# A change to a kernel

A Trainium2 kernel in raw Bass. Each change is traced through the code before it is run; then its result is given, and at the end why.

## The inputs

From the reference program:

~~~python
kernel_name = 'mk_xattn_ffn_d1_seqx_r8_220e33'
~~~

The reference program's inputs, by name, type and shape:

~~~text
x: float32 [8, 256, 256]
ctx_2048: float32 [8, 64, 256]
L0_xattn_Wq: float32 [256, 256]
L0_xattn_bq: float32 [256]
L0_xattn_Wkv: float32 [256, 512]
L0_xattn_bkv: float32 [512]
L0_xattn_Wp: float32 [256, 256]
L0_xattn_bp: float32 [256]
L0_ffn_router_w: float32 [8, 256]
L0_ffn_wg: float32 [8, 256, 256]
L0_ffn_wu: float32 [8, 256, 256]
L0_ffn_wd: float32 [8, 256, 256]
~~~

## The kernel

This version passes the check below. Parts that the changes do not touch are left out, as marked.

~~~python
import concourse.bass as bass
from concourse import mybir
from contextlib import ExitStack
import math
class Signal:
    def __init__(self, sem, per_tile):
        self.sem, self.per_tile = sem, per_tile
    def value(self, tile, nth):
        register, offset = tile
        fixed = self.per_tile * offset + nth
        return fixed if register is None else register * self.per_tile + fixed
def cross_attention_moe(nc, x, ctx_t, wq, wkv, wp, biases, router, w_experts, out):
    fp32, bf16, fp16 = mybir.dt.float32, mybir.dt.bfloat16, mybir.dt.float16
    u8, u16, i32 = mybir.dt.uint8, mybir.dt.uint16, mybir.dt.int32
    ALU = mybir.AluOpType
    ACT = mybir.ActivationFunctionType
    AX = mybir.AxisListType
    P = 128
    TOKENS, D = x.shape
    KEYS = ctx_t.shape[1]
    EXPERTS = router.shape[2]
    HEADS = 16
    HD = D // HEADS
    DC = D // P
    KC = KEYS // P
    TILES = TOKENS // P
    PAIRS = HEADS // 2
    PARTS = 3
    BIAS_ROWS = 65
    SLOT = 64
    ROWS = PARTS * HD
    RING = 4
    LAG = 2
    ABS_SPLIT = 5
    ABS_COUNTS = (2, 2, 2, 1, 1, 1)
    WP_AT = 6
    W_FROM, W_EACH = 6, 2
    MAGIC = 1.5 * 2.0 ** 23
    LEVELS = 255.0
    OFFSET = 1024.0
    LN_EPS = 1e-5
    Q_EPS = 1e-5
    S_EPS = 1e-8
# ... lines 44 to 46 left out
    with ctx:
        def sb(name, shape, dt):
            return ctx.enter_context(nc.sbuf_tensor(name, shape, dt))
        def pb(name, shape, dt):
            return ctx.enter_context(nc.psum_tensor(name, shape, dt))
        def sem(name):
            return ctx.enter_context(nc.semaphore(name))
        def signal(name, per_tile=1):
            return Signal(sem(name), per_tile)
# ... lines 56 to 68 left out
        gu_w = sb("gu_w", [P, DC, EXPERTS, 2, D], bf16)
        dn_w = sb("dn_w", [P, DC, EXPERTS, D], bf16)
        w_abs = sb("w_abs", [P, 3, EXPERTS], fp32)
        w_scratch = sb("w_scratch", [P, DC, D], bf16)
        w_step = sb("w_step", [P, 3, EXPERTS], fp32)
        w_inv = sb("w_inv", [P, 3, EXPERTS], fp32)
        tab = sb("tab", [P, 2, EXPERTS], fp32)
        tab_t = sb("tab_t", [P, EXPERTS], fp32)
        ident = sb("ident", [P, P], fp32)
        ident_b = sb("ident_b", [P, P], bf16)
        ones = sb("ones", [P, P], fp32)
        minus_off = sb("minus_off", [P, P], fp16)
        V_half = sb("V_half", [P, KC // 2, D], fp16)
        V_sum = sb("V_sum", [P, D], fp16)
        minus_half = sb("minus_half", [P, 1], fp32)
        eps = sb("eps", [P, 1], fp32)
        minus_magic = sb("minus_magic", [P, 1], fp32)
# ... lines 86 to 90 left out
        V = sb("V", [P, KC, D], fp16)
# ... lines 92 to 98 left out
        k_rep = sb("k_rep", [P, KC, HEADS, SLOT], bf16)
# ... lines 100 to 123 left out
        probs = sb("probs", [P, RING, 2, KEYS], fp16)
        probsT = sb("probsT", [P, RING, 2 * KC, P], fp16)
# ... lines 126 to 134 left out
        ln2 = sb("ln2", [P, D], fp32)
# ... lines 136 to 138 left out
        a_inv = sb("a_inv", [P, 1], fp32)
        a_m = sb("a_m", [P, D], fp32)
        a_q = sb("a_q", [P, D], bf16)
        aT = sb("aT", [P, DC, P], bf16)
# ... lines 143 to 151 left out
        maskT = sb("maskT", [P, 2, EXPERTS, P], bf16)
        am = sb("am", [P, DC, EXPERTS, P], bf16)
        g_relu = sb("g_relu", [P, D], fp32)
        g_square = sb("g_square", [P, D], fp32)
# ... lines 156 to 159 left out
        h_mul = sb("h_mul", [P, 1], fp32)
        y_scale = sb("y_scale", [P, 2, 1], fp32)
        h_m = sb("h_m", [P, D], fp32)
        h_q = sb("h_q", [P, D], bf16)
        hT = sb("hT", [P, DC, P], bf16)
        hm = sb("hm", [P, DC, EXPERTS, P], bf16)
        y = sb("y", [P, 2, D], fp32)
        scores = [pb(f"scores{i}", [P, 2, KEYS], fp32) for i in range(2)]
        heads_out = pb("heads_out", [P, 2 * D], fp32)
        front = pb("front", [P, 2 * D], fp32)
        back = pb("back", [P, 2 * D], fp32)
        ffn = pb("ffn", [P, 2 * D], fp32)
        front_b = front[:, :].bitcast(bf16).rearrange("p (n q) -> p n q", q=P)
        back_b = back[:, :].bitcast(bf16).rearrange("p (n q) -> p n q", q=P)
        k_psum_v = scores[0][:, :, :].rearrange("p a (b n) -> p (a b) n", n=D)
        got_bias = sem("got_bias")
        got_kv = sem("got_kv")
        got_wq = sem("got_wq")
        got_wp = sem("got_wp")
        got_router = sem("got_router")
        got_experts = [sem(f"got_experts{e}") for e in range(EXPERTS)]
# ... lines 181 to 234 left out
        exp_done = signal("exp_done", HEADS)
        probsT_done = [signal(f"probsT_done{i}", 16 * PAIRS // RING) for i in range(RING)]
        pv_done = signal("pv_done", PAIRS)
# ... lines 238 to 251 left out
        a_chain = signal("a_chain", 3)
        a_m_done = signal("a_m_done")
        a_q_done = signal("a_q_done")
        l_chain = signal("l_chain", 3)
        mask_done = signal("mask_done")
# ... lines 257 to 260 left out
        aT_done = signal("aT_done", 16)
        maskT_psum = signal("maskT_psum")
        maskT_done = signal("maskT_done")
        am_done = signal("am_done", DC)
        gu_psum = signal("gu_psum")
        relu_done = signal("relu_done")
        square_done = signal("square_done")
        h_done = signal("h_done")
        h_chain = signal("h_chain", 4)
        y_scale_done = signal("y_scale_done")
        h_m_done = signal("h_m_done")
        h_q_done = signal("h_q_done")
        hT_done = signal("hT_done", 16)
        last_hT_psum = sem("last_hT_psum")
        hm_done = signal("hm_done", DC)
        y_psum = signal("y_psum")
        y_done = signal("y_done")
        KV, QP = slice(0, 2 * D), slice(2 * D, 4 * D)
        key_banks = [a[:, :].bitcast(bf16).rearrange("p (n q) -> p n q", q=P) for a in (back, ffn, heads_out, back)]
        def shift(tile, by):
            return tile[0], tile[1] + by
        def number(tile):
            return tile[1] if tile[0] is None else None
        def exists(tile):
            return tile[0] is not None or 0 <= tile[1] < TILES
        def unit(tile, pair):
            return shift(tile, pair // PAIRS), pair % PAIRS
        def after(eng, what, tile, nth=None):
            if not exists(tile):
                return
            eng.wait_ge(what.sem, what.value(tile, what.per_tile if nth is None else nth))
        def tile_slot(tile, slots):
            return tile[1] % slots
        def parity(tile):
            return tile[1] % 2
        LOOP_FROM, LOOP_TO, LOOP_BY = 4, TILES - 4, 4
        def run(eng, body):
            for t in range(LOOP_FROM):
                body((None, t))
            with eng.Fori(0, (LOOP_TO - LOOP_FROM) // LOOP_BY) as turn:
                for i in range(LOOP_BY):
                    body((turn * LOOP_BY, LOOP_FROM + i))
            for t in range(LOOP_TO, TILES):
                body((None, t))
# ... lines 305 to 307 left out
        FOURTH_LAST, THIRD_LAST, NEXT_LAST, LAST = ((None, TILES - 4), (None, TILES - 3), (None, TILES - 2),
                                                    (None, TILES - 1))
        def gate_bank(t):
            if number(t) in (TILES - 2, TILES - 1):
                return scores[0][:, parity(t), :]
            return ffn[:, :]
        def mask_bank(t):
            return front_b if number(t) in (TILES - 2, TILES - 1) else back_b
        def x2_slot(t):
            return tile_slot(t, 4)
        def arrived(eng, sems, t):
            p = parity(t)
            fixed = 8 * (t[1] - p) + 16
            eng.wait_ge(sems[p], fixed if t[0] is None else t[0] * 8 + fixed)
        def by_head(a):
            return a.rearrange("p (h d) -> p h d", d=HD)
        @block.sync
        def _(sp):
            def rows(v, t):
                return v[t[1]] if t[0] is None else v[t[0] + t[1]]
            def load(into, done, t):
                sp.dma_start(into[:, parity(t), :], rows(x_v, t)).then_inc(done[parity(t)], 16)
            sp.dma_start(bias_row[:, :], biases.broadcast_to([BIAS_ROWS, 4 * D])).then_inc(got_bias, 16)
            load(x_ln, x_ln_in, (None, 0))
# ... lines 332 to 346 left out
            def turn_probs(t, pair):
# ... lines 348 to 350 left out
                sp.dma_start_transpose(probsT[:, pair % RING, :, :],
                                       probs[:, pair % RING, :, :].rearrange("p a k -> p (a k)")) \
                    .then_inc(probsT_done[pair % RING].sem, 16)
            def store(t):
                sp_after(y_done, t)
                sp.dma_start(rows(out_v, t), y[:, parity(t), :]).then_inc(y_out[parity(t)], 16)
            def turn_input(t):
                sp_after(a_q_done, t)
                sp_after(am_done, shift(t, -1))
                sp.dma_start_transpose(aT[:, :, :], a_q[:, :]).then_inc(aT_done.sem, 16)
            def turn_hidden(t):
                sp_after(h_q_done, t)
                sp_after(hm_done, shift(t, -1))
                sp.dma_start_transpose(hT[:, :, :], h_q[:, :]).then_inc(hT_done.sem, 16)
            def tile_work(t):
                ahead, ahead2, ahead3 = shift(t, 1), shift(t, 2), shift(t, 3)
                back1, ffn1, ffn2, ffn3 = shift(t, -1), shift(t, -2), shift(t, -3), shift(t, -4)
                for u in range(PAIRS):
                    if exists(t):
                        turn_probs(t, u)
                    if u == 1 and exists(ffn2):
                        turn_hidden(ffn2)
                    if u == 3 and exists(ffn3):
                        store(ffn3)
                    if u == 4 and exists(ahead3):
                        sp_after(ln1_done, ahead)
                        load(x_ln, x_ln_in, ahead3)
                    if u == 6 and exists(ahead) and number(t) != 0:
                        sp_after(x2_done, back1)
                        load(x_res, x_res_in, ahead)
                    if u == 7 and exists(back1):
                        turn_input(back1)
            run(sp, tile_work)
            turn_hidden(THIRD_LAST)
            store(FOURTH_LAST)
            turn_input(LAST)
            turn_hidden(NEXT_LAST)
            store(THIRD_LAST)
            store(NEXT_LAST)
            store(LAST)
            for i in range(2):
                sp.wait_ge(y_out[i], 16 * (TILES // 2 + 1))
        def raw(n):
            return w_raw[:, :, n // 3, n % 3, :]
# ... lines 395 to 398 left out
        def _(act):
            act.dma_start(ctxT[:, :, :], ctx_t.rearrange("(c p) k -> p c k", p=P)).then_inc(got_kv, 16)
            act.dma_start(wq_sb[:, :, :], wq.rearrange("(c p) n -> p c n", p=P)).then_inc(got_wq, 16)
            act.wait_ge(zero_ready, 1)
            nc.scalar.activation(first_exp[:, :], eps[:, :], ACT.Exp)
            act.wait_ge(got_kv, 32)
            for e in range(EXPERTS):
                act.dma_start(w_raw[:, :, e, :, :], w_experts[:, :, e].rearrange("c p m n -> p c m n")) \
                    .then_inc(got_experts[e], 16)
            def weights_abs(e):
                act.wait_ge(got_experts[e], 16)
                for m in range(3):
                    if 3 * e + m:
                        act.wait_ge(w_abs_ready, 3 * e + m)
                    nc.scalar.activation(w_scratch[:, :, :], raw(3 * e + m), ACT.Abs,
                                         accum_out=w_abs[:, m, e:e + 1]).then_inc(w_abs_ready, 1)
            def from_psum(psum_ready, done, t, to, bank, func=ACT.Copy):
                after(act, psum_ready, t)
                nc.scalar.activation(to, bank, func).then_inc(done.sem, 1)
            def chunks(bank):
                return bank[:, 0:D].rearrange("p (c q) -> p c q", q=P)
            def first_norm_out(t):
# ... lines 421 to 423 left out
                from_psum(qT_psum, qT_done, t, qT[:, parity(t), :, :], front_b)
            def attention_out(t):
                from_psum(attnT_psum, attnT_done, t, attnT[:, :, :], chunks(back))
            def second_norm_out(t):
                from_psum(lnT2_psum, lnT2_done, t, lnT2[:, :, :], chunks(back))
            def mask_out(t):
                after(act, hm_done, shift(t, -2))
                from_psum(maskT_psum, maskT_done, t, maskT[:, parity(t), :, :], mask_bank(t))
            def gate_out(t):
                from_psum(gu_psum, relu_done, t, g_relu[:, :], gate_bank(t)[:, 0:D], ACT.Relu)
                after(act, relu_done, t)
                after(act, h_done, shift(t, -1))
                nc.scalar.activation(g_square[:, :], g_relu[:, :], ACT.Square).then_inc(square_done.sem, 1)
            def exps(t, pair):
                t, pair = unit(t, pair)
# ... lines 439 to 483 left out
            def tile_work(t):
                ahead, ahead2, ahead3 = shift(t, 1), shift(t, 2), shift(t, 3)
                back1, ffn1, ffn2, ffn3 = shift(t, -1), shift(t, -2), shift(t, -3), shift(t, -4)
                for u in range(PAIRS):
                    exps(t, u + 1)
                    if t[0] is None and 0 <= 8 * t[1] + u - W_FROM - 1 < 3 * EXPERTS // W_EACH:
                        weights_ternary(W_EACH * (8 * t[1] + u - W_FROM - 1))
                    if u == 1:
                        if exists(ffn1):
                            mask_out(ffn1)
                    if u == 2:
                        if exists(back1):
                            attention_out(back1)
                    if u == 4:
                        if exists(ahead):
                            queries_out(ahead)
                    if u == 5:
                        if exists(ahead2):
                            first_norm_out(ahead2)
                    if u == 6:
                        if exists(ffn1):
                            gate_out(ffn1)
                        if exists(back1):
                            second_norm_out(back1)
            run(act, tile_work)
            attention_out(LAST)
            mask_out(NEXT_LAST)
            second_norm_out(LAST)
            gate_out(NEXT_LAST)
            mask_out(LAST)
            gate_out(LAST)
            after(act, hm_done, NEXT_LAST)
            act.wait_ge(last_hT_psum, 1)
            nc.scalar.activation(hT[:, :, :], front_b[:, 0:DC, :], ACT.Copy).then_inc(hT_done.sem, 16)
        @block.gpsimd
        def _(pool):
            for i in range(RING // 2):
                nc.gpsimd.memset(probs[:, 2 * i:2 * i + 2, :, :], OFFSET).then_inc(probs_set, 1)
            pool.wait_ge(zero_ready, 1)
            nc.gpsimd.affine_select(out=ident[:, :], in_=ident[:, :], compare_op=ALU.not_equal, fill=1.0,
                                    base=0, pattern=[[-1, P]], channel_multiplier=1).then_inc(idents_ready, 1)
            nc.gpsimd.memset(bias3[:, QP].bitcast(fp32), 0.0).then_inc(qp_bias_cleared, 1)
            nc.gpsimd.memset(ones_b[:, :], 1.0).then_inc(ones_ready, 1)
            nc.gpsimd.memset(k_rep[:, :, :, ROWS:SLOT].rearrange("p k h s -> p (k h) s"), 0.0).then_inc(ones_ready, 1)
            nc.gpsimd.memset(q_rep[:, :, PARTS, :], 0.0).then_inc(q_rep_set, 1)
            def rstd(t, mv, mv_done, var, v_done, r, done):
                after(pool, mv_done, t)
                nc.gpsimd.tensor_tensor(var[:, :], mv[:, 1:2], eps[:, :], ALU.add).then_inc(v_done.sem, 1)
                after(pool, v_done, t)
                nc.gpsimd.tensor_tensor(r[:, :], var[:, :], minus_half[:, :], ALU.pow).then_inc(done.sem, 1)
            def rounded(t, x, x_ready, nth, inverse, m, m_done, q, q_read, q_done):
                after(pool, x_ready, t, nth)
                carry(pool, "pool")
                nc.gpsimd.tensor_scalar(m[:, :], x[:, :], inverse[:, :], MAGIC, ALU.mult, ALU.add) \
                    .then_inc(m_done.sem, 1)
                after(pool, m_done, t)
                after(pool, q_read, shift(t, -1))
                carry(pool, "pool")
                nc.gpsimd.tensor_scalar(q[:, :], m[:, :], -MAGIC, 1.0, ALU.add, ALU.mult).then_inc(q_done.sem, 1)
# ... lines 543 to 577 left out
            for i in range(2):
                nc.gpsimd.memset(y[:, i, :], 0.0).then_inc(y_out[i], 16)
            q_scales((None, 0))
            bias((None, 0), 0)
            bias((None, 0), 1)
            def value_sums():
                pool.wait_ge(V_ready, 16 * DC)
                nc.gpsimd.tensor_tensor(V_half[:, :, :], V[:, 0:KC // 2, :], V[:, KC // 2:KC, :], ALU.add) \
                    .then_inc(V_half_ready, 1)
                pool.wait_ge(V_half_ready, 1)
                nc.gpsimd.tensor_tensor(V_sum[:, :], V_half[:, 0, :], V_half[:, 1, :], ALU.add) \
                    .then_inc(V_sum_ready, 1)
            def input_rounded(t):
                rounded(t, ln2, a_chain, 3, a_inv, a_m, a_m_done, a_q, aT_done, a_q_done)
            def input_square(t):
                after(pool, a_chain, t, 2)
                nc.gpsimd.tensor_tensor(c1[:, :], a_step[:, :], a_step[:, :], ALU.mult).then_inc(c_chain.sem, 1)
            def hidden_scale(t):
                after(pool, sel_done, t)
                nc.gpsimd.tensor_tensor(c2[:, :], a_step[:, :], sel[:, parity(t), 0:1], ALU.mult) \
                    .then_inc(c_chain.sem, 1)
                after(pool, c_chain, t)
                nc.gpsimd.tensor_tensor(h_scale[:, parity(t), :], c1[:, :], c2[:, :], ALU.mult) \
                    .then_inc(h_scale_done.sem, 1)
            def hidden_rounded(t):
                rounded(t, h, h_chain, 4, h_mul, h_m, h_m_done, h_q, hT_done, h_q_done)
            def result_scale(t):
                after(pool, y_done, shift(t, -2))
                nc.gpsimd.tensor_tensor(y_scale[:, parity(t), :], h_abs[:, :], sel[:, parity(t), 1:2], ALU.mult) \
                    .then_inc(y_scale_done.sem, 1)
# ... lines 608 to 643 left out
                            input_square(back1)
            run(pool, tile_work)
            hidden_rounded(THIRD_LAST)
            result_scale(THIRD_LAST)
            hidden_scale(NEXT_LAST)
            second_rstd(LAST)
            input_rounded(LAST)
            input_square(LAST)
            hidden_rounded(NEXT_LAST)
            result_scale(NEXT_LAST)
            hidden_scale(LAST)
            hidden_rounded(LAST)
            result_scale(LAST)
        @block.vector
        def _(dve):
            nc.vector.memset(ident[:, :], 0.0)
            nc.vector.memset(minus_half[:, :], -0.5)
            nc.vector.memset(eps[:, :], LN_EPS)
# ... lines 662 to 862 left out
            def sums_inverse(t):
                after(dve, exp_done, t)
                after(dve, attn_done, shift(t, -1))
                nc.vector.reciprocal(rz[:, :], z[:, parity(t), :]).then_inc(rz_done.sem, 1)
            def heads_normalised(t):
                after(dve, rz_done, t)
                after(dve, pv_done, t)
                after(dve, attnT_psum, shift(t, -1))
                nc.vector.tensor_tensor(by_head(attn[:, :]), by_head(heads_out[:, 0:D]),
                                        rz[:, :].unsqueeze(2).broadcast_to([P, HEADS, HD]), ALU.mult) \
                    .then_inc(attn_done.sem, 1)
# ... lines 874 to 891 left out
            def input_max(t):
                after(dve, ln2_done, t)
                nc.vector.tensor_reduce(a_max[:, :], ln2[:, :], axis=AX.X, op=ALU.max,
                                        apply_absolute_value=True).then_inc(a_chain.sem, 1)
            def input_step(t):
                after(dve, a_chain, t, 1)
                after(dve, h_scale_done, shift(t, -1))
                nc.vector.tensor_scalar(a_step[:, :], a_max[:, :], 1.0 / 127.0, Q_EPS / 127.0,
                                        ALU.mult, ALU.max).then_inc(a_chain.sem, 1)
            def input_inverse(t):
                after(dve, a_chain, t, 2)
                nc.vector.reciprocal(a_inv[:, :], a_step[:, :]).then_inc(a_chain.sem, 1)
            def logit_max(t):
                after(dve, logits_psum, t)
                nc.vector.tensor_reduce(l_max[:, :], back[:, 0:EXPERTS], axis=AX.X, op=ALU.max) \
                    .then_inc(l_chain.sem, 1)
            def logit_rank(t):
                after(dve, l_chain, t, 1)
                nc.vector.scalar_tensor_tensor(out=l_rank[:, :], in0=back[:, 0:EXPERTS], scalar=l_max[:, :],
                                               in1=order[:, :], op0=ALU.is_equal, op1=ALU.mult) \
                    .then_inc(l_chain.sem, 1)
            def logit_top(t):
                after(dve, l_chain, t, 2)
                nc.vector.tensor_reduce(l_top[:, :], l_rank[:, :], axis=AX.X, op=ALU.max).then_inc(l_chain.sem, 1)
            def expert_mask(t):
                after(dve, l_chain, t, 3)
                after(dve, maskT_psum, shift(t, -1))
                nc.vector.tensor_scalar(mask[:, :], l_rank[:, :], l_top[:, :], 1.0, ALU.is_equal, ALU.mult) \
                    .then_inc(mask_done.sem, 1)
            def expert_steps(t):
                after(dve, mask_done, t)
                nc.vector.tensor_tensor(sel_t[:, :, :], mask[:, :].unsqueeze(1).broadcast_to([P, 2, EXPERTS]),
                                        tab[:, :, :], ALU.mult).then_inc(sel_chain.sem, 1)
            def expert_select(t):
                after(dve, sel_chain, t)
                nc.vector.tensor_reduce(sel[:, parity(t), :], sel_t[:, :, :], axis=AX.X, op=ALU.add) \
                    .then_inc(sel_done.sem, 1)
            def by_expert(t, c, to, src, src_done, done, free):
                if c == 0:
                    after(dve, maskT_done, t)
                    after(dve, src_done, t)
                    after(dve, free, shift(t, -1))
                nc.vector.tensor_tensor(to[:, c, :, :], maskT[:, parity(t), :, :],
                                        src[:, c, :].unsqueeze(1).broadcast_to([P, EXPERTS, P]),
                                        ALU.mult).then_inc(done.sem, 1)
            def hidden(t):
                after(dve, square_done, t)
                after(dve, h_m_done, shift(t, -1))
                nc.vector.tensor_tensor(h[:, :], g_square[:, :], gate_bank(t)[:, D:2 * D], ALU.mult) \
                    .then_inc(h_done.sem, 1)
            def hidden_max(t):
                after(dve, h_done, t)
                nc.vector.tensor_reduce(h_max[:, :], h[:, :], axis=AX.X, op=ALU.max, apply_absolute_value=True) \
                    .then_inc(h_chain.sem, 1)
            def hidden_abs(t):
                after(dve, h_chain, t, 1)
                after(dve, h_scale_done, t)
                after(dve, y_scale_done, shift(t, -1))
                nc.vector.tensor_scalar(h_abs[:, :], h_max[:, :], h_scale[:, parity(t), :], Q_EPS,
                                        ALU.mult, ALU.max).then_inc(h_chain.sem, 1)
            def hidden_inverse(t):
                after(dve, h_chain, t, 2)
                nc.vector.reciprocal(h_inv[:, :], h_abs[:, :]).then_inc(h_chain.sem, 1)
            def hidden_factor(t):
                after(dve, h_chain, t, 3)
                nc.vector.tensor_scalar(h_mul[:, :], h_inv[:, :], h_scale[:, parity(t), :], 127.0,
                                        ALU.mult, ALU.mult).then_inc(h_chain.sem, 1)
            def result(t):
                after(dve, y_psum, t)
                after(dve, y_scale_done, t)
                arrived(dve, y_out, t)
                p = parity(t)
                nc.vector.scalar_tensor_tensor(out=y[:, p, :], in0=ffn[:, 0:D], scalar=y_scale[:, p, :],
                                               in1=x2[:, x2_slot(t), :], op0=ALU.mult, op1=ALU.add) \
                    .then_inc(y_done.sem, 1)
            def tile_work(t):
                ahead, ahead2, ahead3 = shift(t, 1), shift(t, 2), shift(t, 3)
                back1, ffn1, ffn2, ffn3 = shift(t, -1), shift(t, -2), shift(t, -3), shift(t, -4)
                for u in range(PAIRS):
# ... lines 971 to 1022 left out
                            second_norm(back1)
                    if u == 6:
                        if exists(back1):
                            input_max(back1)
                            input_step(back1)
                            input_inverse(back1)
                    if u == 7:
                        if exists(back1):
                            logit_max(back1)
                        if exists(ffn1):
                            hidden(ffn1)
                        if exists(back1):
                            logit_rank(back1)
# ... lines 1036 to 1043 left out
                        output_rows()
                    if t[0] is None and 8 * t[1] + u == W_FROM - 1:
                        weight_steps()
                    if t[0] is None and 0 <= 8 * t[1] + u - W_FROM - 1 < 3 * EXPERTS // W_EACH:
                        weights_ternary(W_EACH * (8 * t[1] + u - W_FROM - 1))
            run(dve, tile_work)
            hidden_inverse(THIRD_LAST)
            sums_inverse(LAST)
            hidden_factor(THIRD_LAST)
            by_expert(FOURTH_LAST, 1, hm, hT, hT_done, hm_done, y_psum)
            heads_normalised(LAST)
            expert_steps(NEXT_LAST)
            expert_select(NEXT_LAST)
            by_expert(NEXT_LAST, 0, am, aT, aT_done, am_done, gu_psum)
            residual(LAST)
            second_stats(LAST)
            second_aggregate(LAST)
            by_expert(NEXT_LAST, 1, am, aT, aT_done, am_done, gu_psum)
            second_norm(LAST)
            input_max(LAST)
            input_step(LAST)
            input_inverse(LAST)
            result(FOURTH_LAST)
            for c in range(DC):
                by_expert(THIRD_LAST, c, hm, hT, hT_done, hm_done, y_psum)
            logit_max(LAST)
            logit_rank(LAST)
            logit_top(LAST)
            expert_mask(LAST)
            expert_steps(LAST)
            expert_select(LAST)
            hidden(NEXT_LAST)
            hidden_max(NEXT_LAST)
            hidden_abs(NEXT_LAST)
            by_expert(LAST, 0, am, aT, aT_done, am_done, gu_psum)
            hidden_inverse(NEXT_LAST)
            hidden_factor(NEXT_LAST)
            by_expert(LAST, 1, am, aT, aT_done, am_done, gu_psum)
            result(THIRD_LAST)
            for c in range(DC):
                by_expert(NEXT_LAST, c, hm, hT, hT_done, hm_done, y_psum)
            hidden(LAST)
            hidden_max(LAST)
            hidden_abs(LAST)
            hidden_inverse(LAST)
            hidden_factor(LAST)
            result(NEXT_LAST)
            for c in range(DC):
                by_expert(LAST, c, hm, hT, hT_done, hm_done, y_psum)
            result(LAST)
        @block.tensor
        def _(pe):
            def add_bias(to, which):
                nc.tensor.matmul(to, ones_b[:, 0:P], bias3[:, which * D:(which + 1) * D], start=True, stop=False)
            def product(to, lhs, rhs, biased=False):
                for c in range(DC):
                    last = nc.tensor.matmul(to, lhs(c), rhs(c), start=(c == 0 and not biased), stop=(c == DC - 1))
                return last
            def turn_norm(t, bank, ln, done, psum):
                after(pe, done, t)
                for c in range(DC):
                    last = nc.tensor.transpose(bank[:, c * P:(c + 1) * P], ln[:, c * P:(c + 1) * P], ident[:, :])
                last.then_inc(psum.sem, 1)
            def queries(t, c):
                if c == 0:
# ... lines 1109 to 1135 left out
            def values(t, pair):
                t, pair = unit(t, pair)
                if not exists(t):
                    return
                if pair == 0:
                    if number(t) == 0:
                        pe.wait_ge(V_sum_ready, 1)
                    after(pe, attn_done, shift(t, -1))
                    nc.tensor.matmul(heads_out[:, 0:D], minus_off[:, :], V_sum[:, :], start=True, stop=False)
                after(pe, probsT_done[pair % RING], t, 16 * (pair // RING + 1))
                for j in range(2):
                    hd = 2 * pair + j
                    for k in range(KC):
                        last = nc.tensor.matmul(heads_out[:, hd * HD:(hd + 1) * HD],
                                                probsT[:, pair % RING, j * KC + k, :],
                                                V[:, k, hd * HD:(hd + 1) * HD], start=False,
                                                stop=(hd == HEADS - 1 and k == KC - 1))
                last.then_inc(pv_done.sem, 1)
# ... lines 1154 to 1190 left out
            FFN_PARTS = 4
            def gate_up(t, part):
                if part == 0:
                    if number(t) == 0:
                        pe.wait_ge(w_ready, 3 * EXPERTS // 2)
                        pe.wait_ge(w_ready_act, 3 * EXPERTS // 2)
                    if number(t) not in (TILES - 2, TILES - 1):
                        after(pe, y_done, shift(t, -2))
                each = DC * EXPERTS // FFN_PARTS
                if part * each % EXPERTS == 0:
                    after(pe, am_done, t, part * each // EXPERTS + 1)
                for i in range(part * each, (part + 1) * each):
                    c, e = i // EXPERTS, i % EXPERTS
                    last = nc.tensor.matmul(gate_bank(t), am[:, c, e, :],
                                            gu_w[:, c, e, :, :].rearrange("p a n -> p (a n)"),
                                            start=(i == 0), stop=(i == DC * EXPERTS - 1))
                if part == FFN_PARTS - 1:
                    last.then_inc(gu_psum.sem, 1)
            def projection(t):
                after(pe, attnT_done, t)
                if number(t) == 0:
                    pe.wait_ge(wp_ready, DC)
                add_bias(back[:, 0:D], 3)
                product(back[:, 0:D], lambda c: attnT[:, c, :], lambda c: wp_sb[:, c, :], biased=True) \
                    .then_inc(proj_psum.sem, 1)
            def route(t):
                if number(t) == 0:
                    pe.wait_ge(got_router, 16)
                after(pe, lnT2_done, t)
                product(back[:, 0:EXPERTS], lambda c: lnT2[:, c, :], lambda c: rT[:, c, :]) \
                    .then_inc(logits_psum.sem, 1)
            def spread_mask(t):
                after(pe, mask_done, t)
                for e in range(EXPERTS):
                    last = nc.tensor.transpose(mask_bank(t)[:, e, :], mask[:, e:e + 1].broadcast_to([P, P]),
                                               ident_b[:, :])
                last.then_inc(maskT_psum.sem, 1)
            def down(t, part):
                if part == 0:
                    if number(t) in (TILES - 3, TILES - 2, TILES - 1):
                        after(pe, y_done, shift(t, -1))
                    else:
                        after(pe, h_done, shift(t, 1))
                each = DC * EXPERTS // FFN_PARTS
                if part * each % EXPERTS == 0:
                    after(pe, hm_done, t, part * each // EXPERTS + 1)
                for i in range(part * each, (part + 1) * each):
                    c, e = i // EXPERTS, i % EXPERTS
                    last = nc.tensor.matmul(ffn[:, 0:D], hm[:, c, e, :], dn_w[:, c, e, :],
                                            start=(i == 0), stop=(i == DC * EXPERTS - 1))
                if part == FFN_PARTS - 1:
                    last.then_inc(y_psum.sem, 1)
            def turn_attention(t):
                if number(t) != TILES - 1:
                    after(pe, maskT_done, shift(t, -1))
                turn_norm(t, back, attn, attn_done, attnT_psum)
            def turn_first_norm(t):
                after(pe, qT_done, shift(t, -1))
                turn_norm(t, front, ln1, ln1_done, lnT1_psum)
            def turn_second_norm(t):
                turn_norm(t, back, ln2, ln2_done, lnT2_psum)
            def tile_work(t):
                ahead, ahead2, ahead3 = shift(t, 1), shift(t, 2), shift(t, 3)
                back1, ffn1, ffn2, ffn3 = shift(t, -1), shift(t, -2), shift(t, -3), shift(t, -4)
                for u in range(PAIRS):
                    score(t, u + 2)
                    if u == 2:
                        if exists(back1):
# ... lines 1259 to 1289 left out
                            gate_up(ffn1, 2)
                        if exists(ahead2):
                            turn_first_norm(ahead2)
                    if u == 6:
                        if exists(back1):
                            turn_second_norm(back1)
                    if u == 7:
                        if exists(back1):
                            route(back1)
                        if exists(ahead2):
                            queries(ahead2, 0)
                    if number(t) == 0 and u == W_FROM - 1:
                        pe.wait_ge(w_abs_ready, 3 * ABS_SPLIT)
                        pe.wait_ge(w_abs_ready_dve, 3 * (EXPERTS - ABS_SPLIT))
                        nc.tensor.matmul(ffn[:, 0:3 * EXPERTS], ones[:, :],
                                         w_abs[:, :, :].rearrange("p m e -> p (m e)"),
                                         start=True, stop=True).then_inc(w_sum_psum, 1)
            run(pe, tile_work)
            values(LAST, PAIRS - 2)
            values(LAST, PAIRS - 1)
            after(pe, mask_done, NEXT_LAST)
            turn_attention(LAST)
            spread_mask(NEXT_LAST)
            down(FOURTH_LAST, 0)
            down(FOURTH_LAST, 1)
            projection(LAST)
            down(FOURTH_LAST, 2)
            down(FOURTH_LAST, 3)
            gate_up(NEXT_LAST, 0)
            gate_up(NEXT_LAST, 1)
            turn_second_norm(LAST)
            gate_up(NEXT_LAST, 2)
            route(LAST)
            gate_up(NEXT_LAST, 3)
            for part in range(FFN_PARTS):
                down(THIRD_LAST, part)
            spread_mask(LAST)
            for part in range(FFN_PARTS):
                gate_up(LAST, part)
            for part in range(FFN_PARTS):
                down(NEXT_LAST, part)
            after(pe, h_q_done, LAST)
            for c in range(DC):
                last = nc.tensor.transpose(front_b[:, c, :], h_q[:, c * P:(c + 1) * P], ident_b[:, :])
            last.then_inc(last_hT_psum, 1)
            for part in range(FFN_PARTS):
                down(LAST, part)
def kernel(**inputs):
    import numpy as np
    import concourse.bacc as bacc
    from concourse.bass_utils import run_bass_kernel_spmd
# ... lines 1341 to 1358 left out
    for name, v in laid.items():
        v = np.ascontiguousarray(v)
        arrays[f"in_{name}"] = v
        args.append(nc.dram_tensor(f"in_{name}", v.shape, mybir.dt.from_np(v.dtype), kind="ExternalInput").ap())
    out = nc.dram_tensor("out_x", (batch * tokens, dim), mybir.dt.float32, kind="ExternalOutput").ap()
# ... lines 1364 to 1367 left out
~~~

## The check

Each version is built for the chip and then run in the instruction-level simulator with its race detector on. The run must end, and the outputs must be finite and agree with the reference within bounds. A version can fail by a data race, a semaphore race, a deadlock, NaN or inf, wrong values, a read of memory that it has not written, or a refusal by the build. The simulator fills memory that was never written with NaN and refuses most reads of bytes that still belong to an earlier tile. The race detector takes semaphore waits and drains, with what follows from them, as order. Queue order serves between TensorE's matmuls and transposes, except in the row-tile case below; on another engine it does not order a compute instruction's write after an earlier compute instruction's read, whatever the distance. It also counts as data races, when nothing orders them, two engines on one PSUM bank and 32-partition quadrant, reads included; two matmuls from different row tiles of one tiling mode into one bank and quadrant; and two Pool instructions in which different Q7 cores both read or both write the same 16 partitions, the cores being counted from each operand's start partition. A wait on an engine's compute instruction covers its earlier compute instructions. Most reads of SBUF or PSUM bytes last written under another tensor's name are refused, padding included.

## Change 1, to the kernel above

~~~diff
--- before.py
+++ after.py
@@ -76,6 +76,7 @@
         tab_t = sb("tab_t", [P, EXPERTS], fp32)
         ident = sb("ident", [P, P], fp32)
         ident_b = sb("ident_b", [P, P], bf16)
+        ident_h = sb("ident_h", [P, P], fp16)
         ones = sb("ones", [P, P], fp32)
         minus_off = sb("minus_off", [P, P], fp16)
         V_half = sb("V_half", [P, KC // 2, D], fp16)
@@ -171,6 +172,8 @@
         ffn = pb("ffn", [P, 2 * D], fp32)
         front_b = front[:, :].bitcast(bf16).rearrange("p (n q) -> p n q", q=P)
         back_b = back[:, :].bitcast(bf16).rearrange("p (n q) -> p n q", q=P)
+        front_h = front[:, :].bitcast(fp16).rearrange("p (n q) -> p n q", q=P)
+        heads_b = heads_out[:, :].bitcast(bf16).rearrange("p (n q) -> p n q", q=P)
         k_psum_v = scores[0][:, :, :].rearrange("p a (b n) -> p (a b) n", n=D)
         got_bias = sem("got_bias")
         got_kv = sem("got_kv")
@@ -272,6 +275,10 @@
         h_q_done = signal("h_q_done")
         hT_done = signal("hT_done", 16)
         last_hT_psum = sem("last_hT_psum")
+        last_aT_psum = sem("last_aT_psum")
+        last_probsT_psum = sem("last_probsT_psum")
+        last_gate_psum = sem("last_gate_psum")
+        ident_h_ready = sem("ident_h_ready")
         hm_done = signal("hm_done", DC)
         y_psum = signal("y_psum")
         y_done = signal("y_done")
@@ -311,6 +318,10 @@
             if number(t) in (TILES - 2, TILES - 1):
                 return scores[0][:, parity(t), :]
             return ffn[:, :]
+        def up_of(t):
+            return scores[1][:, 0, 0:D] if number(t) == TILES - 1 else gate_bank(t)[:, D:2 * D]
+        def result_bank(t):
+            return (back if number(t) == TILES - 1 else ffn)[:, 0:D]
         def mask_bank(t):
             return front_b if number(t) in (TILES - 2, TILES - 1) else back_b
         def x2_slot(t):
@@ -366,7 +377,7 @@
                 ahead, ahead2, ahead3 = shift(t, 1), shift(t, 2), shift(t, 3)
                 back1, ffn1, ffn2, ffn3 = shift(t, -1), shift(t, -2), shift(t, -3), shift(t, -4)
                 for u in range(PAIRS):
-                    if exists(t):
+                    if exists(t) and not (number(t) == TILES - 1 and u == PAIRS - 1):
                         turn_probs(t, u)
                     if u == 1 and exists(ffn2):
                         turn_hidden(ffn2)
@@ -383,7 +394,6 @@
             run(sp, tile_work)
             turn_hidden(THIRD_LAST)
             store(FOURTH_LAST)
-            turn_input(LAST)
             turn_hidden(NEXT_LAST)
             store(THIRD_LAST)
             store(NEXT_LAST)
@@ -501,6 +511,11 @@
                         if exists(ahead2):
                             first_norm_out(ahead2)
                     if u == 6:
+                        if number(t) == TILES - 1:
+                            act.wait_ge(last_probsT_psum, 1)
+                            after(act, pv_done, t, PAIRS - RING)
+                            nc.scalar.activation(probsT[:, (PAIRS - 1) % RING, :, :], front_h, ACT.Copy) \
+                                .then_inc(probsT_done[(PAIRS - 1) % RING].sem, 16)
                         if exists(ffn1):
                             gate_out(ffn1)
                         if exists(back1):
@@ -509,9 +524,16 @@
             attention_out(LAST)
             mask_out(NEXT_LAST)
             second_norm_out(LAST)
+            act.wait_ge(last_aT_psum, 1)
+            after(act, am_done, NEXT_LAST)
+            nc.scalar.activation(aT[:, :, :], heads_b[:, 0:DC, :], ACT.Copy).then_inc(aT_done.sem, 16)
+            mask_out(LAST)
             gate_out(NEXT_LAST)
-            mask_out(LAST)
-            gate_out(LAST)
+            act.wait_ge(last_gate_psum, 1)
+            nc.scalar.activation(g_relu[:, :], gate_bank(LAST)[:, 0:D], ACT.Relu).then_inc(relu_done.sem, 1)
+            after(act, relu_done, LAST)
+            after(act, h_done, NEXT_LAST)
+            nc.scalar.activation(g_square[:, :], g_relu[:, :], ACT.Square).then_inc(square_done.sem, 1)
             after(act, hm_done, NEXT_LAST)
             act.wait_ge(last_hT_psum, 1)
             nc.scalar.activation(hT[:, :, :], front_b[:, 0:DC, :], ACT.Copy).then_inc(hT_done.sem, 16)
@@ -584,6 +606,7 @@
                 pool.wait_ge(V_ready, 16 * DC)
                 nc.gpsimd.tensor_tensor(V_half[:, :, :], V[:, 0:KC // 2, :], V[:, KC // 2:KC, :], ALU.add) \
                     .then_inc(V_half_ready, 1)
+                nc.gpsimd.tensor_copy(ident_h[:, :], ident[:, :]).then_inc(ident_h_ready, 1)
                 pool.wait_ge(V_half_ready, 1)
                 nc.gpsimd.tensor_tensor(V_sum[:, :], V_half[:, 0, :], V_half[:, 1, :], ALU.add) \
                     .then_inc(V_sum_ready, 1)
@@ -647,12 +670,10 @@
             result_scale(THIRD_LAST)
             hidden_scale(NEXT_LAST)
             second_rstd(LAST)
-            input_rounded(LAST)
             input_square(LAST)
+            hidden_scale(LAST)
             hidden_rounded(NEXT_LAST)
             result_scale(NEXT_LAST)
-            hidden_scale(LAST)
-            hidden_rounded(LAST)
             result_scale(LAST)
         @block.vector
         def _(dve):
@@ -936,8 +957,10 @@
                                         ALU.mult).then_inc(done.sem, 1)
             def hidden(t):
                 after(dve, square_done, t)
+                if number(t) == TILES - 1:
+                    after(dve, gu_psum, t)
                 after(dve, h_m_done, shift(t, -1))
-                nc.vector.tensor_tensor(h[:, :], g_square[:, :], gate_bank(t)[:, D:2 * D], ALU.mult) \
+                nc.vector.tensor_tensor(h[:, :], g_square[:, :], up_of(t), ALU.mult) \
                     .then_inc(h_done.sem, 1)
             def hidden_max(t):
                 after(dve, h_done, t)
@@ -956,12 +979,25 @@
                 after(dve, h_chain, t, 3)
                 nc.vector.tensor_scalar(h_mul[:, :], h_inv[:, :], h_scale[:, parity(t), :], 127.0,
                                         ALU.mult, ALU.mult).then_inc(h_chain.sem, 1)
+            def rounded(t, x, inverse, m, m_done, q, q_done):
+                nc.vector.tensor_scalar(m[:, :], x[:, :], inverse[:, :], MAGIC, ALU.mult, ALU.add) \
+                    .then_inc(m_done.sem, 1)
+                after(dve, m_done, t)
+                nc.vector.tensor_scalar(q[:, :], m[:, :], -MAGIC, 1.0, ALU.add, ALU.mult).then_inc(q_done.sem, 1)
+            def input_rounded(t):
+                after(dve, a_chain, t, 3)
+                after(dve, aT_done, shift(t, -1))
+                rounded(t, ln2, a_inv, a_m, a_m_done, a_q, a_q_done)
+            def hidden_rounded(t):
+                after(dve, h_chain, t, 4)
+                after(dve, hT_done, shift(t, -1))
+                rounded(t, h, h_mul, h_m, h_m_done, h_q, h_q_done)
             def result(t):
                 after(dve, y_psum, t)
                 after(dve, y_scale_done, t)
                 arrived(dve, y_out, t)
                 p = parity(t)
-                nc.vector.scalar_tensor_tensor(out=y[:, p, :], in0=ffn[:, 0:D], scalar=y_scale[:, p, :],
+                nc.vector.scalar_tensor_tensor(out=y[:, p, :], in0=result_bank(t), scalar=y_scale[:, p, :],
                                                in1=x2[:, x2_slot(t), :], op0=ALU.mult, op1=ALU.add) \
                     .then_inc(y_done.sem, 1)
             def tile_work(t):
@@ -1026,7 +1062,7 @@
                             input_max(back1)
                             input_step(back1)
                             input_inverse(back1)
-                    if u == 7:
+                    if u == 7 and number(t) != TILES - 1:
                         if exists(back1):
                             logit_max(back1)
                         if exists(ffn1):
@@ -1047,49 +1083,58 @@
                     if t[0] is None and 0 <= 8 * t[1] + u - W_FROM - 1 < 3 * EXPERTS // W_EACH:
                         weights_ternary(W_EACH * (8 * t[1] + u - W_FROM - 1))
             run(dve, tile_work)
+            sums_inverse(LAST)
+            hidden(THIRD_LAST)
+            heads_normalised(LAST)
+            logit_max(NEXT_LAST)
+            hidden_max(THIRD_LAST)
+            logit_rank(NEXT_LAST)
+            hidden_abs(THIRD_LAST)
+            logit_top(NEXT_LAST)
             hidden_inverse(THIRD_LAST)
-            sums_inverse(LAST)
+            expert_mask(NEXT_LAST)
             hidden_factor(THIRD_LAST)
+            expert_steps(NEXT_LAST)
             by_expert(FOURTH_LAST, 1, hm, hT, hT_done, hm_done, y_psum)
-            heads_normalised(LAST)
-            expert_steps(NEXT_LAST)
             expert_select(NEXT_LAST)
-            by_expert(NEXT_LAST, 0, am, aT, aT_done, am_done, gu_psum)
             residual(LAST)
             second_stats(LAST)
             second_aggregate(LAST)
-            by_expert(NEXT_LAST, 1, am, aT, aT_done, am_done, gu_psum)
+            by_expert(NEXT_LAST, 0, am, aT, aT_done, am_done, gu_psum)
             second_norm(LAST)
             input_max(LAST)
             input_step(LAST)
             input_inverse(LAST)
-            result(FOURTH_LAST)
-            for c in range(DC):
-                by_expert(THIRD_LAST, c, hm, hT, hT_done, hm_done, y_psum)
+            input_rounded(LAST)
+            by_expert(NEXT_LAST, 1, am, aT, aT_done, am_done, gu_psum)
             logit_max(LAST)
             logit_rank(LAST)
             logit_top(LAST)
             expert_mask(LAST)
+            result(FOURTH_LAST)
             expert_steps(LAST)
             expert_select(LAST)
+            by_expert(LAST, 0, am, aT, aT_done, am_done, gu_psum)
+            by_expert(LAST, 1, am, aT, aT_done, am_done, gu_psum)
             hidden(NEXT_LAST)
             hidden_max(NEXT_LAST)
             hidden_abs(NEXT_LAST)
-            by_expert(LAST, 0, am, aT, aT_done, am_done, gu_psum)
             hidden_inverse(NEXT_LAST)
             hidden_factor(NEXT_LAST)
-            by_expert(LAST, 1, am, aT, aT_done, am_done, gu_psum)
-            result(THIRD_LAST)
             for c in range(DC):
-                by_expert(NEXT_LAST, c, hm, hT, hT_done, hm_done, y_psum)
+                by_expert(THIRD_LAST, c, hm, hT, hT_done, hm_done, y_psum)
             hidden(LAST)
             hidden_max(LAST)
             hidden_abs(LAST)
             hidden_inverse(LAST)
             hidden_factor(LAST)
-            result(NEXT_LAST)
+            hidden_rounded(LAST)
+            result(THIRD_LAST)
+            for c in range(DC):
+                by_expert(NEXT_LAST, c, hm, hT, hT_done, hm_done, y_psum)
             for c in range(DC):
                 by_expert(LAST, c, hm, hT, hT_done, hm_done, y_psum)
+            result(NEXT_LAST)
             result(LAST)
         @block.tensor
         def _(pe):
@@ -1227,8 +1272,10 @@
                 last.then_inc(maskT_psum.sem, 1)
             def down(t, part):
                 if part == 0:
-                    if number(t) in (TILES - 3, TILES - 2, TILES - 1):
+                    if number(t) in (TILES - 3, TILES - 2):
                         after(pe, y_done, shift(t, -1))
+                    elif number(t) == TILES - 1:
+                        after(pe, mask_done, t)
                     else:
                         after(pe, h_done, shift(t, 1))
                 each = DC * EXPERTS // FFN_PARTS
@@ -1236,7 +1283,7 @@
                     after(pe, hm_done, t, part * each // EXPERTS + 1)
                 for i in range(part * each, (part + 1) * each):
                     c, e = i // EXPERTS, i % EXPERTS
-                    last = nc.tensor.matmul(ffn[:, 0:D], hm[:, c, e, :], dn_w[:, c, e, :],
+                    last = nc.tensor.matmul(result_bank(t), hm[:, c, e, :], dn_w[:, c, e, :],
                                             start=(i == 0), stop=(i == DC * EXPERTS - 1))
                 if part == FFN_PARTS - 1:
                     last.then_inc(y_psum.sem, 1)
@@ -1249,6 +1296,27 @@
                 turn_norm(t, front, ln1, ln1_done, lnT1_psum)
             def turn_second_norm(t):
                 turn_norm(t, back, ln2, ln2_done, lnT2_psum)
+            def turn_last_probs():
+                pe.wait_ge(ident_h_ready, 1)
+                after(pe, exp_done, LAST)
+                for j in range(2):
+                    for k in range(KC):
+                        last = nc.tensor.transpose(front_h[:, j * KC + k, :],
+                                                   probs[:, (PAIRS - 1) % RING, j, k * P:(k + 1) * P], ident_h[:, :])
+                last.then_inc(last_probsT_psum, 1)
+            def turn_last_rows(rows, rows_done, bank, psum):
+                after(pe, rows_done, LAST)
+                for c in range(DC):
+                    last = nc.tensor.transpose(bank[:, c, :], rows[:, c * P:(c + 1) * P], ident_b[:, :])
+                last.then_inc(psum, 1)
+            def last_gate(m):
+                for i in range(DC * EXPERTS):
+                    c, e = i // EXPERTS, i % EXPERTS
+                    if m == 0 and e == 0:
+                        after(pe, am_done, LAST, c + 1)
+                    last = nc.tensor.matmul(gate_bank(LAST)[:, 0:D] if m == 0 else up_of(LAST), am[:, c, e, :],
+                                            gu_w[:, c, e, m, :], start=(i == 0), stop=(i == DC * EXPERTS - 1))
+                last.then_inc(last_gate_psum if m == 0 else gu_psum.sem, 1)
             def tile_work(t):
                 ahead, ahead2, ahead3 = shift(t, 1), shift(t, 2), shift(t, 3)
                 back1, ffn1, ffn2, ffn3 = shift(t, -1), shift(t, -2), shift(t, -3), shift(t, -4)
@@ -1293,6 +1361,9 @@
                     if u == 6:
                         if exists(back1):
                             turn_second_norm(back1)
+                    if number(t) == TILES - 1 and u == 7:
+                        turn_last_probs()
+                        values(t, PAIRS - 2)
                     if u == 7:
                         if exists(back1):
                             route(back1)
@@ -1305,33 +1376,28 @@
                                          w_abs[:, :, :].rearrange("p m e -> p (m e)"),
                                          start=True, stop=True).then_inc(w_sum_psum, 1)
             run(pe, tile_work)
-            values(LAST, PAIRS - 2)
             values(LAST, PAIRS - 1)
             after(pe, mask_done, NEXT_LAST)
             turn_attention(LAST)
+            projection(LAST)
             spread_mask(NEXT_LAST)
-            down(FOURTH_LAST, 0)
-            down(FOURTH_LAST, 1)
-            projection(LAST)
-            down(FOURTH_LAST, 2)
-            down(FOURTH_LAST, 3)
+            for part in range(FFN_PARTS):
+                down(FOURTH_LAST, part)
             gate_up(NEXT_LAST, 0)
+            turn_second_norm(LAST)
             gate_up(NEXT_LAST, 1)
-            turn_second_norm(LAST)
+            route(LAST)
+            turn_last_rows(a_q, a_q_done, heads_b, last_aT_psum)
             gate_up(NEXT_LAST, 2)
-            route(LAST)
+            spread_mask(LAST)
             gate_up(NEXT_LAST, 3)
+            last_gate(0)
+            last_gate(1)
             for part in range(FFN_PARTS):
                 down(THIRD_LAST, part)
-            spread_mask(LAST)
-            for part in range(FFN_PARTS):
-                gate_up(LAST, part)
+            turn_last_rows(h_q, h_q_done, front_b, last_hT_psum)
             for part in range(FFN_PARTS):
                 down(NEXT_LAST, part)
-            after(pe, h_q_done, LAST)
-            for c in range(DC):
-                last = nc.tensor.transpose(front_b[:, c, :], h_q[:, c * P:(c + 1) * P], ident_b[:, :])
-            last.then_inc(last_hT_psum, 1)
             for part in range(FFN_PARTS):
                 down(LAST, part)
 def kernel(**inputs):
~~~

### Trace

**Step 1. The diff in order.**
- New SBUF `ident_h` [P,P] fp16, 256 bytes per partition.
- New PSUM views: `front_h` (fp16 over `front`) and `heads_b` (bf16 over `heads_out`).
- New semaphores: `last_aT_psum`, `last_probsT_psum`, `last_gate_psum`, `ident_h_ready`.
- `up_of(LAST)` is `scores[1][:, 0, 0:D]`. `result_bank(LAST)` is `back[:, 0:D]`.
- SP: drops `turn_probs(LAST, 7)` and `turn_input(LAST)`.
- ACT: copies `front_h` to `probsT` slot 3 and `heads_b` to `aT`. `mask_out(LAST)` moves before `gate_out(NEXT_LAST)`. `gate_out(LAST)` is written out with `last_gate_psum`.
- Pool: writes `ident_h`, drops both roundings of LAST, moves `hidden_scale(LAST)` forward.
- DVE: takes those roundings, skips u == 7 of LAST, has a new tail order.
- PE: `down` gets a new wait and bank; adds `turn_last_probs`, `turn_last_rows`, `last_gate`; new tail order.

**Step 2. Shapes and space.** `maskT[:, p]` is [P, EXPERTS, P] and is copied from all of `front_b`. One 2 KiB bank holds 1024 bf16 values, so EXPERTS = 8, and D = 256 and DC = 2. `probsT` slot 3 is [P, 2*KC, P]; with KEYS = 512 it is 8 blocks, equal to `front_h`. Growth is 256 bytes. The new PE transposes have matching 2-byte input, identity and PSUM output; the ACT copies read PSUM and write SBUF, which the engine can do.

**Step 3. Is `ident_h` written before use?** Pool copies it from `ident` and increments `ident_h_ready`; PE waits for 1. The `ident` fill is an earlier Pool instruction over the same partitions, and the wait on `V_ready` stands between. The Trainium skill's "GPSIMD Engine Reference" warns about reads across cores, but the operands share start partition 0, so each core reads its own rows. Whether Pool's own fill has a wait before this read depends partly on left-out lines (543 to 577). Nothing printed shows a failure.

**Step 4. Can the pair 7 path stall or race?** PE issues `turn_last_probs` after `exp_done` of LAST. ACT issued all exps by u = 6, before it waits `last_probsT_psum`. ACT also waits `pv_done` at 8*LAST + 4, so pairs 0 to 3 are consumed and slot 3 is free. The +16 takes `probsT_done[3]` to its second multiple for that tile, and `values(LAST, 7)` waits for 32 within it. PE reaches `turn_last_probs` before `route`, which needs ACT's later `lnT2_done`. `spread_mask(NEXT_LAST)` overwrites `front` only after `values(LAST, 7)` waited for ACT's copy. This path closes.

**Step 5. `heads_b` and `aT`.** `a_q_done(LAST)` is from DVE, after `heads_normalised(LAST)` read `heads_out`. ACT waits `am_done(NEXT_LAST)` = DC*(TILES-1) before overwriting `aT`. On DVE, `by_expert(NEXT_LAST, 1, am...)` comes after `input_rounded(LAST)` and depends on nothing of the `aT` copy, so the copy runs.

**Step 6. Pool without `hidden_rounded(LAST)`.** `result_scale(LAST)` reads `h_abs` and lost the `h_chain` wait. It still waits `y_done(THIRD_LAST)`, and DVE issues `result(THIRD_LAST)` after `hidden_abs(LAST)`. A wait on DVE covers its earlier instructions. Closed.

**Step 7. `mask_out(LAST)` against the new DVE order.** ACT's tail is: `attention_out(LAST)`, `mask_out(NEXT_LAST)`, `second_norm_out(LAST)`, the `aT` copy, `mask_out(LAST)`, `gate_out(NEXT_LAST)`.

`mask_out` begins with `after(act, hm_done, shift(t, -2))`. For LAST = TILES-1 this is TILES-3 = THIRD_LAST, so ACT waits `hm_done` >= DC*(TILES-2) = 2*(TILES-2).

Who raises it that far? The last increments before are `by_expert(FOURTH_LAST, 1, hm...)`, giving 2*(TILES-3). The next two come from `for c in range(DC): by_expert(THIRD_LAST, c, hm...)`. No tile-loop call supplies them: the old passing tail issued both chunks for THIRD_LAST, and the new one still does.

Where does that loop stand in the new DVE stream? The printed order is: `expert_select(LAST)`, `by_expert(LAST, 0, am...)`, `by_expert(LAST, 1, am...)`, `hidden(NEXT_LAST)`, `hidden_max`, `hidden_abs`, `hidden_inverse`, `hidden_factor`, then the THIRD_LAST hm loop.

`by_expert(LAST, 0, am...)` has c == 0, so it runs `after(dve, maskT_done, t)`: `maskT_done` >= TILES. That last increment is made only by `mask_out(LAST)` on ACT.

**Step 8. Is there an escape from the cycle?** ACT waits for `hm_done` of THIRD_LAST. DVE cannot issue it, since its in-order stream is held at the wait for `maskT_done(LAST)`. Only ACT's copy behind the blocked wait raises that count. `hidden(NEXT_LAST)` also needs `square_done(NEXT_LAST)`, which ACT produces after `mask_out(LAST)`, a second loop over the same engines. In the old order DVE issued the THIRD_LAST hm products before `by_expert(LAST, 0, am...)`, so the wait was met. `after` skips only nonexistent tiles, and THIRD_LAST exists. The cycle holds on every schedule.

**Step 9. PE beyond that point.** PE runs through `spread_mask(LAST)` and `gate_up(NEXT_LAST, 3)`, then waits in `last_gate(0)` for `am_done(LAST, 1)`. It supplies neither missing count.

**Step 10. `g_relu` in the LAST gate.** The Relu of LAST overwrites `g_relu`, which Square of NEXT_LAST reads. It waits only `last_gate_psum`, which follows `am_done(LAST)`. DVE now issues those products before `hidden(NEXT_LAST)`, so `square_done(NEXT_LAST)` is not behind that semaphore, and queue order on ACT does not serve for a write after a read. This would be a data race, but the Relu sits behind `mask_out(LAST)` and is never issued.

**Step 11. Remaining places.** `down(LAST)` into `back` waits `mask_done(LAST)`, after DVE's last logit reads. `turn_last_rows` for `h_q` writes `front` after DVE waited `maskT_done(LAST)`. Both are orderly, though never reached.

**Step 12. Forecast.** The circular wait of ACT on `hm_done(THIRD_LAST)` and DVE on `maskT_done(LAST)` is certain and comes before the possible `g_relu` race. The run should stop in the tail with ACT, DVE, PE, Pool and SP waiting: a deadlock.

Verdict before the run: it deadlocks (chance of passing: 2 in 100).

### Result

The version deadlocked.

~~~text
DeadlockException: Deadlock detected!
simulate(): machine quiescent with 40 timeline(s) still parked — deadlock:
  core 0 I-1750: parked on SemWait { wait: SyncWait { sync_type: semaphore, id: 220, ant_name: Some("hm_done"), wait_mode: sem_ge_imm, wait_value: Some(28), wait_reg: None }, receive_overhead_ns: 4 }
  core 0 I-2927: parked on SemWait { wait: SyncWait { sync_type: semaphore, id: 210, ant_name: Some("h_chain"), wait_mode: sem_ge_imm, wait_value: Some(60), wait_reg: None }, receive_overhead_ns: 8 }
  core 0 I-4474: parked on SemWait { wait: SyncWait { sync_type: semaphore, id: 204, ant_name: Some("maskT_done"), wait_mode: sem_ge_imm, wait_value: Some(16), wait_reg: None }, receive_overhead_ns: 11 }
  core 0 I-6965: parked on SemWait { wait: SyncWait { sync_type: semaphore, id: 205, ant_name: Some("am_done"), wait_mode: sem_ge_imm, wait_value: Some(31), wait_reg: None }, receive_overhead_ns: 29 }
~~~

## Trying a fix

Steps 7 and 8 found it: ACT waits `hm_done` 28 in `mask_out(LAST)`, DVE `maskT_done` 16. Pool's `h_chain` 60 and PE's `am_done` 31 follow. THIRD_LAST's `hm` products must come before LAST's `am` products; step 10's `g_relu` race needs a `square_done` wait.

~~~diff
--- before.py
+++ after.py
@@ -531,4 +531,5 @@
             gate_out(NEXT_LAST)
             act.wait_ge(last_gate_psum, 1)
+            after(act, square_done, NEXT_LAST)
             nc.scalar.activation(g_relu[:, :], gate_bank(LAST)[:, 0:D], ACT.Relu).then_inc(relu_done.sem, 1)
             after(act, relu_done, LAST)
@@ -1115,4 +1116,6 @@
             expert_steps(LAST)
             expert_select(LAST)
+            for c in range(DC):
+                by_expert(THIRD_LAST, c, hm, hT, hT_done, hm_done, y_psum)
             by_expert(LAST, 0, am, aT, aT_done, am_done, gu_psum)
             by_expert(LAST, 1, am, aT, aT_done, am_done, gu_psum)
@@ -1122,6 +1125,4 @@
             hidden_inverse(NEXT_LAST)
             hidden_factor(NEXT_LAST)
-            for c in range(DC):
-                by_expert(THIRD_LAST, c, hm, hT, hT_done, hm_done, y_psum)
             hidden(LAST)
             hidden_max(LAST)
~~~

The moved products need `hT_done` of THIRD_LAST and `y_psum` of FOURTH_LAST, and neither depends on `mask_out(LAST)`. Thus `hm_done` reaches 28 and ACT can raise `maskT_done` to 16. The added wait follows its own Square in ACT's queue, so it cannot block. Counts and space stay the same. The tail beyond the old stop has never run, and left-out lines may hide a race there; the printed waits appear to close it. Chance of passing: 83 in 100.

The patched version passed the check.

The run confirms that both changes together pass the check, though not on a chip. The patch cures the circle while `maskT` slots stay shared. It gives up part of the new order: LAST's `am` products queue behind THIRD_LAST's `hm` products. The try's "must come before" is too strong: a separate mask buffer for LAST, with the `hm_done` wait of `mask_out(LAST)` dropped, would also break the circle. The `square_done` wait was not tested alone.

## Why change 1 failed

The deciding rule comes from the code: each engine's stream stops at a wait whose only increment lies behind the other's. In the first kernel the same ACT wait stood, but DVE issued the THIRD_LAST `hm` products before `by_expert(LAST, 0, am, ...)`, which protected it. A chip would hang too; the Trainium skill's "Debugging Trainium Hangs" names unsatisfiable semaphore waits as a cause (not run).

The trace in hindsight. Step 7 decided it, by following `hm_done` to the products behind `by_expert(LAST, 0, am, ...)`; step 8 closed the cycle. The message bears out both, and step 9's wait.

Step 10's second fault, the LAST Relu overwriting `g_relu` while Square of NEXT_LAST may still read it, was never reached in the failing run. The patched version has `after(act, square_done, NEXT_LAST)` before that Relu, so its pass does not show whether the check would have reported the race.

Step 3 rested on left-out Pool lines, step 4 on the left-out body of `exps` and PE's left-out calls of `values`, and step 7's "No tile-loop call supplies them" on a partly left-out `tile_work`. The message settles the last; the patched version leaves the code of the other two unchanged and passed, so the check found no fault there.

To carry over. When work of several tiles is reordered in one engine's stream, take each wait of the other engines on a moved increment and check that the increment does not now lie behind a wait which only that other engine's later instruction can meet, directly or through further engines. When such a wait guards a buffer slot, find which tiles share the slot before dropping it.
